# A change to a kernel

A Trainium2 kernel in raw Bass. Each change is traced through the code before it is run; then its result is given, and at the end why.

## The inputs

From the reference program:

~~~python
kernel_name = 'mk_xattn_ffn_d1_seqx_r8_339f2f'
~~~

The reference program's inputs, by name, type and shape:

~~~text
x: float32 [16, 56, 256]
ctx_2048: float32 [16, 1500, 256]
L0_xattn_q_w: float32 [256, 2048]
L0_xattn_q_b: float32 [2048]
L0_xattn_k_w: float32 [256, 2048]
L0_xattn_k_b: float32 [2048]
L0_xattn_v_w: float32 [256, 2048]
L0_xattn_v_b: float32 [2048]
L0_xattn_ki_w: float32 [256, 2048]
L0_xattn_ki_b: float32 [2048]
L0_xattn_vi_w: float32 [256, 2048]
L0_xattn_vi_b: float32 [2048]
L0_xattn_o_w: float32 [2048, 256]
L0_xattn_o_b: float32 [256]
L0_xattn_nq_s: float32 [2048]
L0_xattn_nkt_s: float32 [2048]
L0_xattn_nki_s: float32 [2048]
L0_ffn_router_w: float32 [32, 256]
L0_ffn_expert_bias: float32 [32]
L0_ffn_gate_w: float32 [32, 128, 256]
L0_ffn_up_w: float32 [32, 128, 256]
L0_ffn_down_w: float32 [32, 256, 128]
L0_ffn_shared_gate_w: float32 [128, 256]
L0_ffn_shared_up_w: float32 [128, 256]
L0_ffn_shared_down_w: float32 [256, 128]
~~~

## The kernel

This version passes the check below. Parts that the changes do not touch are left out, as marked.

~~~python
import concourse.bass as bass
from concourse import mybir
from contextlib import ExitStack
F32 = mybir.dt.float32
F32R = mybir.dt.float32r
ACT = mybir.ActivationFunctionType
ALU = mybir.AluOpType
ds = bass.ds
P = 128
B, S, DIM = 16, 56, 256
NC = DIM // P
N = B * S
# ... lines 13 to 15 left out
HS = H * S
HALF = HS // 2
IMG_TILES = -(-N_IMG // P)
TXT_TILES = -(-(L - N_IMG) // P)
TILES = IMG_TILES + TXT_TILES
ROWS = [min(P, N_IMG - P * t) for t in range(IMG_TILES)] + \
       [min(P, L - N_IMG - P * t) for t in range(TXT_TILES)]
LONE = IMG_TILES - 1
# ... lines 24 to 27 left out
TOK = 112
WB = DIM + 2
# ... lines 30 to 32 left out
E, K_TOP, I = 32, 4, 128
ALPHA = 7.0
SMALL = {"qb": 0, "nq": 16, "kb": 32, "nk": 64, "vb": 96, "ob": 128, "end": 130}
# ... lines 36 to 62 left out
def layer_norm(nc, ctx, tag, xT, keep, banks, sem):
    make, sem = sem, lambda n: make(f"{tag}_{n}")
    sums, centred, squared, var, var_eps, rstd, rstd_wide, done = [
        sem(n) for n in ("sums", "centred", "squared", "var", "var_eps", "rstd", "rstd_wide", "done")]
# ... lines 67 to 70 left out
    def tensor(pe, ones, ident, meanwhile=(lambda: None, lambda: None)):
        for half in range(2):
# ... lines 73 to 87 left out
        for i in range(NTOK):
            half, at = divmod(TOK * i, N // 2)
# ... lines 90 to 92 left out
    def vector(dve, meanwhile=(lambda: None, lambda: None)):
        dve.wait_ge(sums, 1)
        for c in range(NC):
            nc.vector.scalar_tensor_tensor(keep(c), wide, -1.0 / DIM, xT[:, c, :].rearrange("p (h n) -> p h n", h=2),
                                           ALU.mult, ALU.add).then_inc(centred, 1)
        meanwhile[0]()
        dve.wait_ge(var, 1)
        nc.vector.tensor_scalar(var_sb[:, :], compact[0:TOK, :], 1.0 / DIM, EPS_LN, ALU.mult, ALU.add)\
# ... lines 101 to 103 left out
        for c in range(NC):
            nc.vector.tensor_tensor(keep(c), keep(c), wide, ALU.mult).then_inc(done, 1)
# ... lines 106 to 113 left out
    return tensor, scalar, vector, pool, done
def build(nc, xT_in, ctx_in, lone_in, qw_in, kw_in, kwb_in, vw_in, small_in, router_in, bias_in, ffn_in, out):
    ctx = ExitStack()
    with ctx:
        def sb(name, shape, dt=F32, stack=ctx):
# ... lines 119 to 125 stand in the diff
        ones = sb("ones", [P, P])
        minus_half = sb("minus_half", [P, 16])
        attn = ExitStack()
        with attn:
            small = sb("small", [P, SMALL["end"]], stack=attn)
# ... lines 131 to 138 left out
            u_stage = sb("u_stage", [P, U_RING, 4, N], stack=attn)
            u_raw = sb("u_raw", [P, 4, HS], stack=attn)
            q_rms_wide = sb("q_rms_wide", [P, N], stack=attn)
            is_safe = sb("is_safe", [1, 1], mybir.dt.int32, attn)
            u_stored = [sem(f"u_stored{i}", attn) for i in range(U_RING)]
            u_dram = nc.dram_tensor("absorbed_queries", [H, P, 4, N], F32, kind="Internal").ap()
# ... lines 145 to 162 left out
def prologue(nc, xT_in, kwb_in, small_in, psum, xT, ident, ones, minus_half, zeros, small, key_scale, bias_high,
             bias_low, v_bias, x_high, x_low, gram_high, gram_low, lin_rows, lin_pick, ones_r, square_w):
    ctx = ExitStack()
    with ctx:
        sb = lambda n, s, dt=F32: ctx.enter_context(nc.sbuf_tensor(n, s, dt))
        spent = []
        def sem(n):
            spent.append(nc.alloc_semaphore(name=n))
            return spent[-1]
# ... lines 172 to 200 left out
        def _(sp):
            sp.dma_start(xT[:, :, :], xT_in).then_inc(x_loaded, 16)
            sp.dma_start(small[:, :], small_in).then_inc(small_loaded, 16)
# ... lines 204 to 208 left out
        def _(gp):
            nc.gpsimd.memset(ident[:, :], 0.0).then_inc(ident_ready, 1)
            nc.gpsimd.memset(ones[:, :], 1.0).then_inc(const_ready, 1)
# ... lines 212 to 221 left out
        def _(pe):
            def gram(heads):
                for h in heads:
                    pe.wait_ge(kw_split, h + 1)
                    for s in range(2):
                        high, low = [x[:, h % 2, s * WB:(s + 1) * WB] for x in (kw_high, kw_low)]
# ... lines 228 to 243 left out
            nc.tensor.matmul(psum[:, 0, 0:2], ones[:, :], bb_cols[:, :], start=True, stop=True).then_inc(cols_wide, 1)
# ... lines 245 to 266 left out
        def _(dve):
            dve.wait_ge(const_ready, 1)
            nc.vector.tensor_copy(ones_r[:, :], ones[:, :])
            nc.vector.tensor_scalar(lin_pick[:, :], ones[:, :], 0.0, None, ALU.mult).then_inc(pick_ready, 1)
            dve.wait_ge(pick_ready, 1)
            for row in (0, 32):
                nc.vector.tensor_copy(lin_pick[row:row + 1, :], ones[row:row + 1, :]).then_inc(pick_ready, 1)
            dve.wait_ge(small_loaded, 16)
            for s in range(2):
                nc.vector.scalar_tensor_tensor(key_scale[:, s, :], nk[:, s, :], float(D) ** -0.5, nq, ALU.mult,
                                               ALU.mult).then_inc(scale_ready, 1)
# ... lines 278 to 281 left out
            nc.vector.tensor_tensor(v_bias[:, :], vb[:, 0, :], vb[:, 1, :], ALU.add).then_inc(scale_ready, 1)
            dve.wait_ge(bias_high_ready, 1)
            nc.vector.tensor_tensor(bias_diagonal[1], bias_cols[:, :, :], bias_diagonal[0].bitcast(F32),
                                    ALU.subtract).then_inc(bias_split, 1)
# ... lines 286 to 289 left out
            def square_weights():
                dve.wait_ge(square_w_zero, 1)
                dve.wait_ge(scale_ready, 2)
                nc.vector.tensor_copy(square_w[:, :, 0], ones[:, 0:H]).then_inc(square_w_ready, 1)
                for h in range(H):
                    nc.vector.tensor_tensor(square_w[:, h, 1 + 2 * h:3 + 2 * h], key_scale[:, :, h], key_scale[:, :, h],
                                            ALU.mult).then_inc(square_w_ready, 1)
            def split(heads):
                for h in heads:
                    dve.wait_ge(kw_high_ready, h + 1)
                    nc.vector.tensor_tensor(kw_low[:, h % 2, :], kw[:, h % KW, :], kw_high[:, h % 2, :].bitcast(F32),
                                            ALU.subtract).then_inc(kw_split, 1)
# ... lines 302 to 311 left out
            nc.vector.tensor_tensor(gram_low[:, :, :, :].rearrange("p s c n -> p (s c) n"),
                                    psum[:, GRAM:GRAM + 4, 0:WB],
                                    gram_high[:, :, :, :].bitcast(F32).rearrange("p s c n -> p (s c) n"),
                                    ALU.subtract).then_inc(gram_split, 1)
# ... lines 316 to 321 left out
            nc.vector.tensor_tensor(lin_low[:, :, 0:DIM], psum[:, 1:3, 0:DIM], lin_rows[:, :, 0:DIM].bitcast(F32),
                                    ALU.subtract).then_inc(lin_ready, 1)
            for s in range(2):
                nc.vector.tensor_tensor(lin_low[:, s, DIM:WB], psum[:, 0, s:s + 1].to_broadcast([P, WB - DIM]),
                                        lin_rows[:, s, DIM:WB].bitcast(F32), ALU.subtract).then_inc(lin_ready, 1)
# ... lines 327 to 329 left out
def project(nc, qw_in, kw_in, psum, ident, minus_half, zeros, small, key_scale, bias_high, bias_low, x_high, x_low,
            square_w, u_dram, beta_dram, u_stage, u_raw, q_rms_wide, is_safe, u_stored, banks_set, first_tiles):
    ctx = ExitStack()
    with ctx:
        sb = lambda n, s, dt=F32: ctx.enter_context(nc.sbuf_tensor(n, s, dt))
        sem = lambda n: ctx.enter_context(nc.semaphore(n))
# ... lines 336 to 373 left out
        def emptied(unit):
            kind = unit[0]
# ... lines 376 to 426 left out
        def sync_stores(sp, s, heads=range(H - U_RING, H)):
# ... lines 428 to 430 left out
        def tensor(pe):
# ... lines 432 to 483 left out
            at = claim(("flip",))
# ... lines 485 to 492 left out
            for half in range(2):
                at = claim(("wide", half))
# ... lines 495 to 502 left out
            at = claim(("flat",))
# ... lines 504 to 572 left out
        def vector(dve):
            V = nc.vector
            def weights_q(h):
                dve.wait_ge(wq_high_ready, h + 1)
                V.tensor_tensor(wq_low[:, h % WRING, :], wq_stage[:, h % LOADS, :],
                                wq_high[:, h % WRING, :].bitcast(F32), ALU.subtract).then_inc(wq_split, 1)
# ... lines 579 to 624 left out
            V.tensor_scalar(q_ms[:, :], sums[:, :, 0], 1.0 / INNER, EPS_RMS, ALU.mult, ALU.add).then_inc(q_ms_ready, 1)
# ... lines 626 to 629 left out
            for step in (1, 2):
                dve.wait_ge(q_rms_ready, 1)
                dve.wait_ge(bound_step, step)
                V.tensor_tensor(bound_sq[:, :], bound_sq[:, :], q_rms[:, :], ALU.mult).then_inc(bound_step, 1)
# ... lines 634 to 644 left out
            V.tensor_tensor(beta[:, :].rearrange("p (h n) -> p h n", h=2), psum[0:2 * H, BETA:BETA + 2, 0:HALF],
                            q_rms_wide[0:2 * H, :].rearrange("p (h n) -> p h n", h=2), ALU.mult).then_inc(beta_ready, 1)
# ... lines 647 to 652 left out
def attend(nc, ctx_in, lone_in, qw_in, kw_in, psum, ident, minus_half, zeros, small, key_scale, bias_high, bias_low, x_high,
# ... lines 654 to 656 left out
    with ctx:
        sb = lambda n, s, dt=F32: ctx.enter_context(nc.sbuf_tensor(n, s, dt))
        spent = []
        def sem(n):
            spent.append(nc.alloc_semaphore(name=n))
            return spent[-1]
# ... lines 663 to 686 left out
        def first_betas(sp, s):
            sp.dma_start(beta_wide[:, s, :].rearrange("p (h q) -> p h q", h=H),
                         beta_rows[s, :, 0:S].partition_broadcast(P)).then_inc(beta_loaded[s], 16)
# ... lines 690 to 711 left out
        def first_low(gp):
            nat = slice(DIM, 2 * DIM)
            for t in range(PREP):
# ... lines 715 to 718 left out
                nc.gpsimd.tensor_tensor(c_twice[:, t, 0:DIM], stage[:, t, nat], c_low[:, t, nat].bitcast(F32),
                                        ALU.add).then_inc(stage_used, 1)
# ... lines 721 to 749 left out
        at = 2 * HS + DIM + 1
# ... lines 751 to 798 left out
        def _(sp):
# ... lines 800 to 804 left out
            def load_rms(it, s, signal):
                sp.dma_start(rms_batch[:, s, :], q_rms_wide[:, ds(S * it, S)]).then_inc(signal, 16)
            def load_u(it, s, signal):
                load_rms(it, s, signal)
                for r in (2 * s, 2 * s + 1):
                    sp.dma_start(u_raw[:, r, :].rearrange("p (h q) -> p h q", h=H),
                                 u_dram[:, :, r, ds(S * it, S)].rearrange("h p q -> p h q")).then_inc(signal, 16)
# ... lines 812 to 814 left out
            def load_beta(it, s):
                sp.dma_start(beta_wide[:, s, :].rearrange("p (h q) -> p h q", h=H),
                             beta_rows[s, :, ds(S * it, S)].partition_broadcast(P)).then_inc(beta_loaded[s], 16)
# ... lines 818 to 954 left out
            with sp.Else():
                for s in range(2):
                    sp.sem_inc(u_loaded[s], 48)
                batches(sp, body_of(True), tail)
        @block.tensor
        def _(pe):
            pe.sem_inc(scores_done, CREDIT["scores_done"])
            pe.sem_inc(av_done, CREDIT["av_done"])
            pe.sem_inc(sum_wide, CREDIT["sum_wide"])
            pe.sem_inc(max_scores, CREDIT["max_scores"])
# ... lines 965 to 1009 left out
            def average(it, u):
# ... lines 1011 to 1015 left out
                first, last_tile = t in (0, IMG_TILES), t in (LONE - 1, TILES - 1)
# ... lines 1017 to 1093 left out
        def _(act):
            act.sem_inc(exp_done, CREDIT["exp_done"])
            act.sem_inc(o_copied, CREDIT["o_copied"])
            act.sem_inc(sum_copied, CREDIT["sum_copied"])
            def copy(out, in_, **kw):
                return nc.scalar.activation(out, in_, ACT.Copy, **kw)
            def prepare(it, t):
# ... lines 1101 to 1105 left out
                copy(c_high[:, k, :], stage[:, st, :]).then_inc(ctx_high, 1)
            def split_u(it, s, half):
# ... lines 1108 to 1111 left out
                copy(u_high[:, 2 * s:2 * s + 2, cols], u_raw[:, 2 * s:2 * s + 2, cols]).then_inc(u_high_ready, 1)
# ... lines 1113 to 1124 left out
            def split_lone(it, half):
                act.wait_ge(lone_summed, 2 * it + half + 1)
                act.wait_ge(scores_done, UNITS * (it - 1) + 2 * LONE + half + 1 + CREDIT["scores_done"])
                copy(lone_high[:, half, :], lone_terms[:, half, :]).then_inc(lone_high_ready, 1)
            def copy_o(it, half):
                act.wait_ge(av_done, AVERAGES * it + averaged(UNITS - 2 + half) + CREDIT["av_done"])
                act.wait_ge(o_stored[TEXT], 32 * it + CREDIT["o_stored"])
                copy(o_raw[:, 2:4, cols_of(half)], psum[:, O + 2 * half:O + 2 * half + 2, 0:HALF]).then_inc(o_copied, 1)
            def copy_sum(it, s, half):
# ... lines 1134 to 1136 left out
                copy(sum_row[0:1, 2 * s + half, :], psum[0:1, GRAM, 0:HALF]).then_inc(sum_copied, 1)
# ... lines 1138 to 1169 left out
            def maxima(it):
                act.wait_ge(max_u_scaled, 2 * (it + 1))
                copy(u_high[:, :, :], u_raw[:, :, :]).then_inc(max_u_high, 1)
                for t in range(TILES):
                    act.wait_ge(max_loaded, 16 * (TILES * it + t + 1))
                    act.wait_ge(max_scores, TILES * it + t + CREDIT["max_scores"])
                    copy(c_high[:, MAX_SLOT, :], stage[:, MAX_SLOT, :]).then_inc(max_high, 1)
# ... lines 1177 to 1183 left out
        def _(dve):
            dve.sem_inc(probs_split, CREDIT["probs_split"])
            dve.sem_inc(sum_added, CREDIT["sum_added"])
            dve.sem_inc(sum_split, CREDIT["sum_split"])
            dve.sem_inc(recip_ready, CREDIT["recip_ready"])
            dve.sem_inc(norm_summed, CREDIT["norm_summed"])
            dve.sem_inc(max_tile_done, CREDIT["max_tile_done"])
# ... lines 1191 to 1229 left out
            def add(it, u):
# ... lines 1231 to 1249 left out
            def terms_of_lone(it, half):
# ... lines 1251 to 1256 left out
                nc.vector.scalar_tensor_tensor(terms, u_raw[:, 1, cols_of(half)], lone_keys[:, ds(NC * it + 1, 1)],
                                               terms, ALU.mult, ALU.add).then_inc(lone_summed, 1)
# ... lines 1259 to 1300 left out
            def maxima(it):
# ... lines 1302 to 1307 left out
                for t in range(TILES):
# ... lines 1309 to 1313 left out
                    nc.vector.tensor_tensor(max_twice[:, 0:DIM], stage[:, MAX_SLOT, nat],
                                            c_low[:, MAX_SLOT, nat].bitcast(F32), ALU.add).then_inc(max_terms, 1)
                    dve.wait_ge(max_terms, T + 1)
                    dve.wait_ge(max_scores, T + 1 + CREDIT["max_scores"])
                    nc.vector.tensor_tensor_reduce(out=junk[:, :], in0=psum[:, GRAM, 0:DIM + 1], in1=max_twice,
                                                   scale=1.0 / INNER, scalar=EPS_RMS, op0=ALU.mult,
                                                   op1=ALU.add, accum_out=max_ms[:, one]).then_inc(max_summed, 1)
# ... lines 1321 to 1336 left out
                    dve.sem_inc(max_tile_done, 1)
                dve.wait_ge(max_summed, TILES * (it + 1))
                nc.vector.tensor_tensor(max_inverse, max_ms, max_root, ALU.mult).then_inc(max_steps, 1)
# ... lines 1340 to 1349 left out
                nc.vector.tensor_scalar(negative, max_cols, -1.0, None, ALU.mult).then_inc(max_found, 1)
# ... lines 1351 to 1368 left out
        def _(gp):
            gp.sem_inc(stage_used, CREDIT["stage_used"])
            gp.sem_inc(o_scaled, CREDIT["o_scaled"])
            gp.sem_inc(lone_split, CREDIT["lone_split"])
# ... lines 1373 to 1381 left out
            def twice(it, t):
# ... lines 1383 to 1386 left out
                if t == LONE:
                    nc.gpsimd.tensor_tensor(lone_row[:, :], stage[:, st, 0:DIM]
                                            .rearrange("p (c n) -> p c n", c=NC)[:, :, 0],
                                            zeros[:, :].to_broadcast([P, NC]), ALU.add).then_inc(lone_copied, 1)
                nat = slice(DIM, 2 * DIM)
                nc.gpsimd.tensor_tensor(c_twice[:, slot(t, TWICE_RING), 0:DIM], stage[:, st, nat],
                                        c_low[:, k, nat].bitcast(F32), ALU.add).then_inc(stage_used, 1)
            def scale_rows(s, heads, rms):
                at = u_raw[:, 2 * s:2 * s + 2, heads.start * S:heads.stop * S].rearrange("p r (h q) -> p r h q", q=S)
                wide = rms.unsqueeze(1).unsqueeze(1).to_broadcast([P, 2, heads.stop - heads.start, S])
                return nc.gpsimd.tensor_tensor(at, at, wide, ALU.mult)
            def scale_u(it, s, half):
                if half == 0:
                    gp.wait_ge(u_loaded[s], 48 * (it + 1))
                scale_rows(s, slice(8 * half, 8 * half + 8), rms_batch[:, s, :]).then_inc(u_scaled, 1)
            def scale_first(s, half):
                gp.wait_ge(u_loaded[s], 48)
                scale_rows(s, slice(8 * half, 8 * half + 8), q_rms_wide[:, 0:S]).then_inc(u_scaled, 1)
            def first_rows(heads, n):
                at = slice(heads.start * S, heads.stop * S)
                raw, high, low = [x[:, 0:2, at] for x in (u_raw, u_high, u_low)]
                scale_rows(IMAGE, heads, q_rms_wide[:, 0:S]).then_inc(first_split, 1)
                gp.wait_ge(first_split, n + 1)
                nc.gpsimd.tensor_copy(high, raw).then_inc(first_split, 1)
                gp.wait_ge(first_split, n + 2)
                nc.gpsimd.tensor_tensor(low, raw, high.bitcast(F32), ALU.subtract).then_inc(first_split, 1)
# ... lines 1413 to 1418 left out
            def split_lone(it, half):
                gp.wait_ge(lone_high_ready, 2 * it + half + 1)
                nc.gpsimd.tensor_tensor(lone_low[:, half, :], lone_terms[:, half, :], lone_high[:, half, :].bitcast(F32),
                                        ALU.subtract).then_inc(lone_split, 1)
            def scale_o(it, s, half):
# ... lines 1424 to 1430 left out
                at = o_raw[:, 2 * s:2 * s + 2, cols]
                nc.gpsimd.tensor_tensor(at, at, recip_wide[:, s, cols].unsqueeze(1).to_broadcast([P, 2, HALF]),
                                        ALU.mult).then_inc(o_scaled, 1)
# ... lines 1434 to 1465 left out
            def maxima(it):
                gp.wait_ge(max_u_loaded, 16 * 8 * (it + 1))
                for s in range(2):
                    scale_rows(s, slice(0, H), rms_batch[:, s, :]).then_inc(max_u_scaled, 1)
# ... lines 1470 to 1482 left out
            gp.sem_inc(u_scaled, 2)
            gp.sem_inc(u_high_ready, 2)
            gp.sem_inc(u_split, 2)
# ... lines 1486 to 1494 left out
def outputs(nc, vw_in, psum, xT, zeros, small, v_bias, o_dram, spent):
    ctx = ExitStack()
    with ctx:
        sb = lambda n, s, dt=F32: ctx.enter_context(nc.sbuf_tensor(n, s, dt))
        sem = lambda n: ctx.enter_context(nc.semaphore(n))
        LOADS, RING, OW_RING, VCOLS, WCOLS = 4, 2, 3, 3 * DIM, 2 * DIM
# ... lines 1501 to 1594 left out
        def _(dve):
# ... lines 1596 to 1601 left out
            def average(n):
                dve.wait_ge(o_high_ready, n + 1)
                V.tensor_tensor(o_low[:, n % RING, :, :], o_stage[:, n % LOADS, :, :],
                                o_high[:, n % RING, :, :].bitcast(F32), ALU.subtract).then_inc(o_split, 1)
            def take(n):
                h = n // 2
                dve.wait_ge(v_high_ready, n + 1)
                V.scalar_tensor_tensor(v_low[:, n % RING, :], psum[:, V_BANK + n % 4, 0:HALF], v_bias[:, h:h + 1],
                                       v_high[:, n % RING, :].bitcast(F32), ALU.add, ALU.subtract).then_inc(v_split, 1)
# ... lines 1611 to 1620 left out
            for half in range(2):
                dve.wait_ge(y_done, 2 * (H - 1) + half + 1)
                for c in range(NC):
                    at = xT[:, c, half * HALF:(half + 1) * HALF]
                    V.scalar_tensor_tensor(at, psum[:, Y + 2 * half + c, 0:HALF],
                                           small[:, SMALL["ob"] + c:SMALL["ob"] + c + 1], at, ALU.add, ALU.add)\
# ... lines 1627 to 1629 left out
        def _(gp):
            nc.clear_and_free_semaphores(spent)
            for h in range(H):
                gp.wait_ge(vw_high_ready, h + 1)
                nc.gpsimd.tensor_tensor(vw_low[:, h % RING, :], v_stage[:, h % LOADS, 0:WCOLS],
                                        vw_high[:, h % RING, :].bitcast(F32), ALU.subtract)
                gp.wait_ge(ow_high_ready, h + 1)
                nc.gpsimd.tensor_tensor(ow_low[:, h % OW_RING, :], v_stage[:, h % LOADS, WCOLS:VCOLS],
                                        ow_high[:, h % OW_RING, :].bitcast(F32), ALU.subtract).then_inc(w_split, 1)
def experts(nc, router_in, bias_in, ffn_in, out, probs_dram, psum, xT, ident, ones, minus_half):
    ctx = ExitStack()
    with ctx:
        sb = lambda n, s, dt=F32: ctx.enter_context(nc.sbuf_tensor(n, s, dt))
        sem = lambda n: ctx.enter_context(nc.semaphore(n))
        RT = N // P
# ... lines 1645 to 1650 stand in the diff
        e_bias = sb("e_bias", [P, E])
        logit, absolute, u, w, lnw, big, small, mask, score = [
            sb(n, [P, RT, E]) for n in ("logit", "absolute", "exp_abs", "one_plus", "ln_one_plus", "log1p_big",
                                        "log1p_small", "mask", "score")]
        ranked, picked = sb("ranked", [P, RT, E + 4]), sb("picked", [P, RT, E + 4])
# ... lines 1656 to 1662 stand in the diff
        gate, gated, scaled_gate, up, h = [sb(n, [P, 2, N // 2]) for n in ("gate", "gated", "scaled_gate", "up", "h")]
        h_high, h_low = sb("h_high", [P, 2, N // 2], F32R), sb("h_low", [P, 2, N // 2], F32R)
        HN = N // 2
        DOWN, GATE_UP = 0, 4
        router_loaded, x_high_ready, x_split = (
            sem("router_loaded"), sem("ffn_x_high_ready"), sem("ffn_x_split"))
        logits_done, chain, act_chain = sem("logits_done"), sem("router_chain"), sem("router_act")
# ... lines 1670 to 1676 stand in the diff
                             "h_high_ready", "h_split", "down_done")]
        out_ready = sem("out_ready")
        ln_pe, ln_act, ln_dve, ln_pool, ln_done = layer_norm(
            nc, ctx, "ln2", xT, lambda c: xn[:, c, :].rearrange("p (h n) -> p h n", h=2), psum[:, 0:3, :], sem)
        block = ctx.enter_context(nc.Block())
        def triples(eng, body):
            body(0, True)
            with eng.Fori(1, (E + 1) // RING) as k:
                body(k, False)
        @block.sync
        def _(sp):
            def load_weights(e, i):
                sp.wait_ge(w_split, e - RING + 1 + credit["w_split"])
                sp.dma_start(w_stage[:, i, :], ffn_in[ds(e, 1), :, :].rearrange("a p n -> p (a n)"))\
# ... lines 1691 to 1702 stand in the diff
            def body(k, first):
# ... lines 1704 to 1710 stand in the diff
                sp.wait_ge(out_ready, c + 1)
                sp.dma_start(out[:, c, :], xT[:, c, :]).then_inc(out_stored, 16)
# ... lines 1713 to 1727 stand in the diff
            triples(gp, body)
        @block.tensor
        def _(pe):
            pe.sem_inc(down_done, credit["down_done"])
            def three(out, high, low, rhigh, rlow, start, stop):
                nc.tensor.matmul(out, high, rhigh, start=start, stop=False)
                nc.tensor.matmul(out, high, rlow, start=False, stop=False)
                return nc.tensor.matmul(out, low, rhigh, start=False, stop=stop)
            ln_pe(pe, ones, ident)
            pe.wait_ge(router_loaded, 32)
            pe.wait_ge(ln_done, NC)
            for i in range(RT):
                for c in range(NC):
                    last = nc.tensor.matmul(psum[:, 3, i * E:(i + 1) * E], xn[:, c, i * P:(i + 1) * P],
# ... lines 1742 to 1744 left out
            def gate_up(k, j):
                i, half, v = j // 2, j % 2, 2 * RING * k + j
                if half == 0:
                    pe.wait_ge(w_split, RING * k + i + 1 + credit["w_split"])
                pe.wait_ge(up_clipped, v - 1 + credit["clipped"])
                for m in range(2):
                    for c in range(NC):
                        cols = slice(m * DIM + c * P, m * DIM + (c + 1) * P)
                        r = slice(half * HN, (half + 1) * HN)
                        last = three(psum[:, GATE_UP + 2 * half + m, 0:HN], w_high[:, i, cols], w_low[:, i, cols],
                                     x_high[:, c, r], x_low[:, c, r], c == 0, c == NC - 1)
# ... lines 1756 to 1786 stand in the diff
                down((E + 1) // RING - 1, j, False, True)
        @block.scalar
        def _(act):
            copy = lambda out, in_: nc.scalar.activation(out, in_, ACT.Copy)
            def split(e, i, k_loads):
                act.wait_ge(w_loaded[i], 16 * k_loads)
                act.wait_ge(down_done, 2 * (e - RING + 1) + credit["down_done"])
                copy(w_high[:, i, :], w_stage[:, i, :]).then_inc(w_high_ready, 1)
            ln_act(act)
            split(0, 0, 1)
            for c in range(NC):
                act.wait_ge(ln_done, c + 1)
                copy(x_high[:, c, :], xn[:, c, :]).then_inc(x_high_ready, 1)
            act.wait_ge(chain, 2)
            nc.scalar.activation(u[:, :, :], absolute[:, :, :], ACT.Exp, scale=-1.0).then_inc(act_chain, 1)
            act.wait_ge(chain, 3)
            nc.scalar.activation(lnw[:, :, :], w[:, :, :], ACT.Ln).then_inc(act_chain, 1)
            act.wait_ge(chain, SOFTPLUS_STEPS)
            nc.scalar.activation(score[:, :, :], big[:, :, :], ACT.Sqrt).then_inc(act_chain, 1)
            def silu(v, half):
# ... lines 1807 to 1827 stand in the diff
            high(2 * (E + 1) - 1, 1)
# ... lines 1829 to 1835 stand in the diff
                dve.wait_ge(w_high_ready, e + 1)
                V.tensor_tensor(w_low[:, i, :], w_stage[:, i, :], w_high[:, i, :].bitcast(F32), ALU.subtract)\
                    .then_inc(w_split, 1)
            def clip(v, half):
                dve.wait_ge(gate_up_done, v + 1)
                V.tensor_scalar(gate[:, half, :], psum[:, GATE_UP + 2 * half, 0:HN], ALPHA, -ALPHA, ALU.min, ALU.max)\
# ... lines 1842 to 1848 stand in the diff
                V.tensor_tensor(x_low[:, c, :], xn[:, c, :], x_high[:, c, :].bitcast(F32), ALU.subtract)\
                    .then_inc(x_split, 1)
            steps = [0]
            def link(ins):
                steps[0] += 1
                ins.then_inc(chain, 1)
                dve.wait_ge(chain, steps[0])
            dve.wait_ge(logits_done, 1)
            link(V.tensor_copy(logit[:, :, :], psum[:, 3, 0:RT * E].rearrange("p (t e) -> p t e", t=RT)))
            link(V.scalar_tensor_tensor(absolute[:, :, :], logit[:, :, :], -1.0, logit[:, :, :], ALU.mult, ALU.max))
            dve.wait_ge(act_chain, 1)
            link(V.tensor_scalar(w[:, :, :], u[:, :, :], 1.0, None, ALU.add))
# ... lines 1861 to 1886 stand in the diff
            link(V.memset(top[:, :, K_TOP:8], -1e30))
            for t in range(RT):
                V.match_replace(picked[:, t, :], top[:, t, :], ranked[:, t, :], -3e38)
            link(V.memset(mask[:, :, :], 0.0))
            link(V.tensor_tensor(mask[:, :, :], picked[:, :, 0:E], ranked[:, :, 0:E], ALU.is_lt))
            link(V.tensor_tensor(score[:, :, :], score[:, :, :], mask[:, :, :], ALU.mult))
            link(V.tensor_reduce(p_sum[:, :], score[:, :, :], mybir.AxisListType.X, ALU.add))
            link(V.tensor_scalar(p_sum[:, :], p_sum[:, :], 1e-20, None, ALU.add))
            link(V.reciprocal(p_rec[:, :], p_sum[:, :]))
            link(V.tensor_tensor(probs[:, :, :], score[:, :, :], p_rec[:, :].unsqueeze(2).to_broadcast([P, RT, E]),
                                 ALU.mult))
            assert steps[0] == ROUTER_STEPS - 2, steps
            split(1, 1)
# ... lines 1900 to 1906 stand in the diff
                V.tensor_tensor(h[:, half, :], up[:, half, :], scaled_gate[:, half, :], ALU.mult).then_inc(h_ready, 1)
            def low(v, half):
                dve.wait_ge(h_high_ready, v + 1)
                V.tensor_tensor(h_low[:, half, :], h[:, half, :], h_high[:, half, :].bitcast(F32), ALU.subtract)\
                    .then_inc(h_split, 1)
            def body(k, first):
                for j in range(2 * RING):
                    v = 2 * RING * k + j
                    if j % 2 == 1 and not (first and j == 1):
# ... lines 1916 to 1924 stand in the diff
            multiply(v, 1)
            low(v, 1)
            dve.wait_ge(down_done, 2 * (E + 1) + credit["down_done"])
            for c in range(NC):
# ... lines 1929 to 1936 stand in the diff
    x = np.asarray(a["x"]).reshape(N, DIM)
    context = np.asarray(a["ctx_2048"])
    tiles = np.zeros((B, TILES, P, DIM), np.float32)
    start = 0
    for t, n in enumerate(ROWS):
# ... lines 1942 to 1949 left out
    f = {k[len("L0_ffn_"):]: np.asarray(v) for k, v in a.items() if k.startswith("L0_ffn_")}
    by_head = lambda w: w.reshape(NC, P, H, D).transpose(2, 1, 0, 3).reshape(H, P, DIM)
    flipped = lambda w: w.reshape(DIM, H, D).transpose(1, 2, 0)
    row = lambda v: v.reshape(H, D).T
    small = np.concatenate([row(g["q_b"]), row(g["nq_s"]), row(g["ki_b"]), row(g["k_b"]), row(g["nki_s"]),
# ... lines 1955 to 1962 stand in the diff
        "xT": chunks(x.T), "ctx": packed,
        "lone": context[:, N_IMG - 1].reshape(B, NC, P).transpose(2, 0, 1).reshape(P, B * NC), "qw": by_head(g["q_w"]),
        "kw": np.concatenate([flipped(g["ki_w"]), flipped(g["k_w"])], axis=2),
        "kwb": np.concatenate([x for w, b in (("ki_w", "ki_b"), ("k_w", "k_b"))
                               for x in (flipped(g[w]), g[b].reshape(H, D, 1), g[b].reshape(H, D, 1))], axis=2),
        "vw": np.concatenate([by_head(g["vi_w"]), by_head(g["v_w"]), g["o_w"].reshape(H, D, DIM)], axis=2),
        "small": small, "router": chunks(f["router_w"].T), "bias": f["expert_bias"][None], "ffn": ffn,
    }
def kernel(**inputs):
# ... lines 1972 to 1976 left out
    args = [nc.dram_tensor(k, v.shape, mybir.dt.from_np(v.dtype), kind="ExternalInput").ap()
            for k, v in arrays.items()]
    out = nc.dram_tensor("outT", (P, NC, N), F32, kind="ExternalOutput").ap()
# ... lines 1980 to 1982 left out
~~~

## The check

Each version is built for the chip and then run in the instruction-level simulator with its race detector on. The run must end, and the outputs must be finite and agree with the reference within bounds. A version can fail by a data race, a semaphore race, a deadlock, NaN or inf, wrong values, a read of memory that it has not written, or a refusal by the build. The simulator fills memory that was never written with NaN and refuses most reads of bytes that still belong to an earlier tile.

## Change 1, to the kernel above

~~~diff
--- before.py
+++ after.py
@@ -119,7 +119,7 @@
             return stack.enter_context(nc.sbuf_tensor(name, shape, dt))
         def sem(name, stack=ctx):
             return stack.enter_context(nc.semaphore(name))
-        probs_dram = nc.dram_tensor("probs_by_expert", [E + 1, N], F32, kind="Internal").ap()
+        probs_dram = nc.dram_tensor("probs_by_expert", [E, N], F32, kind="Internal").ap()
         psum = ctx.enter_context(nc.psum_tensor("psum", [P, 8, 512], F32))
         xT = sb("xT", [P, NC, N])
         ident = sb("ident", [P, P])
@@ -1645,6 +1645,7 @@
         RING = 3
         WCOLS = 3 * DIM
         credit = {"w_split": RING, "scaled": 2 * RING, "down_done": 2 * RING, "h_split": 2, "clipped": 2}
+        SHARED = 2
         xn = sb("ffn_xn", [P, NC, N])
         x_high, x_low = sb("ffn_x_high", [P, NC, N], F32R), sb("ffn_x_low", [P, NC, N], F32R)
         router = sb("router", [P, NC, E])
@@ -1656,7 +1657,7 @@
         top = sb("top", [P, RT, 8])
         p_sum, p_rec = sb("chosen_sum", [P, RT]), sb("chosen_rec", [P, RT])
         probs = sb("router_probs", [P, RT, E])
-        probs_T = sb("probs_T", [E + 1, N])
+        probs_T = sb("probs_T", [E, N])
         w_stage = sb("e_stage", [P, RING, WCOLS])
         w_high, w_low = sb("e_high", [P, RING, WCOLS], F32R), sb("e_low", [P, RING, WCOLS], F32R)
         p_wide = sb("p_wide", [P, RING, N])
@@ -1670,7 +1671,7 @@
         flipped, probs_stored, out_stored = sem("flipped"), sem("probs_stored"), sem("out_stored")
         w_loaded = [sem(f"e_loaded{i}") for i in range(RING)]
         p_loaded = [sem(f"p_loaded{i}") for i in range(RING)]
-        p_first, p_first_copied = sem("p_first"), sem("p_first_copied")
+        shared_ready, shared_split = sem("shared_ready"), sem("shared_split")
         w_high_ready, w_split = sem("e_high_ready"), sem("e_split")
         gate_up_done, gate_clipped, up_clipped, silu_done, scaled, h_ready, h_high_ready, h_split, down_done = [
             sem(n) for n in ("gate_up_done", "gate_clipped", "up_clipped", "silu_done", "gate_scaled", "h_ready",
@@ -1691,12 +1692,13 @@
                     .then_inc(w_loaded[i], 16)
             def load_probs(e, i):
                 sp.wait_ge(scaled, 2 * (e - RING + 1) + credit["scaled"])
-                sp.dma_start(p_wide[:, i, :], probs_dram[ds(e, 1), :].partition_broadcast(P))\
+                sp.dma_start(p_wide[:, i, :], probs_dram[ds(e - 1, 1), :].partition_broadcast(P))\
                     .then_inc(p_loaded[i], 16)
             sp.dma_start(router[:, :, :], router_in).then_inc(router_loaded, 16)
             sp.dma_start(e_bias[:, :], bias_in.partition_broadcast(P)).then_inc(router_loaded, 16)
             load_weights(0, 0)
             load_weights(1, 1)
+            load_weights(2, 2)
             sp.wait_ge(chain, ROUTER_STEPS)
             sp.dma_start(probs_dram, probs_T[:, :]).then_inc(probs_stored, 16)
             sp.wait_ge(probs_stored, 16)
@@ -1704,7 +1706,8 @@
                 for i in range(RING):
                     if not (first and i == 0):
                         load_probs(RING * k + i, i)
-                    load_weights(RING * k + i + 2, (i + 2) % RING)
+                    if not (first and i == 0):
+                        load_weights(RING * k + i + 2, (i + 2) % RING)
             triples(sp, body)
             sp.wait_ge(w_loaded[(E + 2) % RING], 16 * ((E + 2) // RING + 1))
             for c in range(NC):
@@ -1713,15 +1716,23 @@
             sp.wait_ge(out_stored, 16 * NC)
         @block.gpsimd
         def _(gp):
-            gp.sem_inc(scaled, credit["scaled"])
+            gp.sem_inc(scaled, credit["scaled"] + SHARED)
             ln_pool(gp, minus_half)
+            for half in range(SHARED):
+                gp.wait_ge(silu_done, half + 1)
+                gp.wait_ge(up_clipped, half + 1 + credit["clipped"])
+                nc.gpsimd.tensor_tensor(h[:, half, :], up[:, half, :], gated[:, half, :], ALU.mult)\
+                    .then_inc(shared_ready, 1)
+            for half in range(SHARED):
+                gp.wait_ge(h_high_ready, half + 1)
+                nc.gpsimd.tensor_tensor(h_low[:, half, :], h[:, half, :], h_high[:, half, :].bitcast(F32), ALU.subtract)\
+                    .then_inc(shared_split, 1)
             def body(k, first):
                 for j in range(2 * RING):
                     i, half, v = j // 2, j % 2, 2 * RING * k + j
-                    if first and i == 0:
-                        gp.wait_ge(p_first_copied, half + 1)
-                    else:
-                        gp.wait_ge(p_loaded[i], 16 * (k + 1 - int(i == 0)))
+                    if first and j < SHARED:
+                        continue
+                    gp.wait_ge(p_loaded[i], 16 * (k + 1 - int(i == 0)))
                     gp.wait_ge(silu_done, v + 1)
                     nc.gpsimd.tensor_tensor(scaled_gate[:, half, :], gated[:, half, :],
                                             p_wide[:, i, half * HN:(half + 1) * HN], ALU.mult).then_inc(scaled, 1)
@@ -1756,31 +1767,38 @@
                 last.then_inc(gate_up_done, 1)
             def down(k, j, start, stop):
                 i, half, v = j // 2, j % 2, 2 * RING * k + j
-                pe.wait_ge(h_split, v + 1 + credit["h_split"])
+                if start and j < SHARED:
+                    pe.wait_ge(shared_split, j + 1)
+                else:
+                    pe.wait_ge(h_split, v + 1 + credit["h_split"])
                 for c in range(NC):
                     cols = slice(2 * DIM + c * P, 2 * DIM + (c + 1) * P)
                     last = three(psum[:, DOWN + 2 * half + c, 0:HN], w_high[:, i, cols], w_low[:, i, cols],
                                  h_high[:, half, :], h_low[:, half, :], start, stop)
                 last.then_inc(down_done, 1)
-            for j in range(2):
+            for j in range(3):
                 gate_up(0, j)
             pe.wait_ge(chain, ROUTER_STEPS - 2)
             for i in range(RT):
                 last = nc.tensor.transpose(psum[0:E, i // 4, (i % 4) * P:(i % 4 + 1) * P], probs[:, i, :],
                                            ident[:, :])
             last.then_inc(flipped, 1)
+            gate_up(0, 3)
             pe.wait_ge(chain, ROUTER_STEPS)
-            for half in range(2):
-                nc.tensor.matmul(psum[:, 2 + half, 0:HN], ones[0:1, :], probs_T[0:1, half * HN:(half + 1) * HN],
-                                 start=True, stop=True).then_inc(p_first, 1)
-            pe.wait_ge(p_first_copied, 2)
+            for j in range(SHARED):
+                down(0, j, True, False)
+            for j in range(4, 2 * RING):
+                gate_up(0, j)
+            for j in range(SHARED, 2 * RING - 2):
+                down(0, j, False, False)
             def body(k, first):
+                if first:
+                    return
                 for j in range(2 * RING):
-                    if not (first and j < 2):
-                        gate_up(k, j)
+                    gate_up(k, j)
                     if j >= 2:
-                        down(k, j - 2, first and j < 4, False)
-                    elif not first:
+                        down(k, j - 2, False, False)
+                    else:
                         down(k - 1, 2 * RING - 2 + j, False, False)
             triples(pe, body)
             for j in (4, 5):
@@ -1807,21 +1825,19 @@
                 act.wait_ge(gate_clipped, v + 1)
                 act.wait_ge(scaled, v - 1 + credit["scaled"])
                 nc.scalar.activation(gated[:, half, :], gate[:, half, :], ACT.Silu).then_inc(silu_done, 1)
-            def high(v, half):
-                act.wait_ge(h_ready, v + 1)
+            def high(v, half, wait_shared=False):
+                if wait_shared:
+                    act.wait_ge(shared_ready, half + 1)
+                else:
+                    act.wait_ge(h_ready, v + 1)
                 act.wait_ge(down_done, v - 1 + credit["down_done"])
                 copy(h_high[:, half, :], h[:, half, :]).then_inc(h_high_ready, 1)
             def body(k, first):
                 for j in range(2 * RING):
                     v = 2 * RING * k + j
                     silu(v, j % 2)
-                    if first and j == 1:
-                        for half in range(2):
-                            act.wait_ge(p_first, half + 1)
-                            copy(p_wide[:, 0, half * HN:(half + 1) * HN], psum[:, 2 + half, 0:HN])\
-                                .then_inc(p_first_copied, 1)
                     if not (first and j == 0):
-                        high(v - 1, (j - 1) % 2)
+                        high(v - 1, (j - 1) % 2, first and j - 1 < SHARED)
                     if j % 2 == 0:
                         split(RING * k + j // 2 + 1, (j // 2 + 1) % RING, k + 1 + (j // 2 + 1) // RING)
             triples(act, body)
@@ -1829,7 +1845,8 @@
         @block.vector
         def _(dve):
             dve.sem_inc(w_split, credit["w_split"])
-            dve.sem_inc(h_split, credit["h_split"])
+            dve.sem_inc(h_split, credit["h_split"] + SHARED)
+            dve.sem_inc(h_ready, SHARED)
             dve.sem_inc(up_clipped, credit["clipped"])
             V = nc.vector
             def split(e, i):
@@ -1842,7 +1859,6 @@
                     .then_inc(gate_clipped, 1)
                 V.tensor_scalar(up[:, half, :], psum[:, GATE_UP + 2 * half + 1, 0:HN], ALPHA, -ALPHA, ALU.min,
                                 ALU.max).then_inc(up_clipped, 1)
-            V.memset(probs_T[E:E + 1, :], 1.0)
             ln_dve(dve, (lambda: split(0, 0), lambda: None))
             for c in range(NC):
                 dve.wait_ge(x_high_ready, c + 1)
@@ -1861,26 +1877,23 @@
             link(V.tensor_scalar(big[:, :, :], w[:, :, :], -1.0, 1e-30, ALU.add, ALU.max))
             link(V.reciprocal(mask[:, :, :], big[:, :, :]))
             link(V.tensor_tensor(big[:, :, :], mask[:, :, :], u[:, :, :], ALU.mult))
+            link(V.tensor_scalar(small[:, :, :], u[:, :, :], 1 / 5, None, ALU.mult))
+            for term in (-1 / 4, 1 / 3, -1 / 2, 1.0):
+                link(V.scalar_tensor_tensor(small[:, :, :], small[:, :, :], term, u[:, :, :], ALU.add, ALU.mult))
             dve.wait_ge(act_chain, 2)
             link(V.tensor_tensor(big[:, :, :], big[:, :, :], lnw[:, :, :], ALU.mult))
-            link(V.tensor_scalar(small[:, :, :], u[:, :, :], 1 / 5, -1 / 4, ALU.mult, ALU.add))
-            for term in (1 / 3, -1 / 2, 1.0):
-                link(V.tensor_tensor(small[:, :, :], small[:, :, :], u[:, :, :], ALU.mult))
-                link(V.tensor_scalar(small[:, :, :], small[:, :, :], term, None, ALU.add))
-            link(V.tensor_tensor(small[:, :, :], small[:, :, :], u[:, :, :], ALU.mult))
-            link(V.tensor_scalar(mask[:, :, :], u[:, :, :], 1 / 64, None, ALU.is_lt))
             link(V.tensor_tensor(small[:, :, :], small[:, :, :], big[:, :, :], ALU.subtract))
-            link(V.tensor_tensor(small[:, :, :], small[:, :, :], mask[:, :, :], ALU.mult))
+            link(V.scalar_tensor_tensor(small[:, :, :], u[:, :, :], 1 / 64, small[:, :, :], ALU.is_lt, ALU.mult))
             link(V.tensor_tensor(small[:, :, :], small[:, :, :], big[:, :, :], ALU.add))
             link(V.scalar_tensor_tensor(big[:, :, :], logit[:, :, :], 0.0, small[:, :, :], ALU.max, ALU.add))
             assert steps[0] == SOFTPLUS_STEPS, steps
             link(V.memset(ranked[:, :, E:E + 4], -1e30))
+            clip(0, 0)
             dve.wait_ge(router_loaded, 32)
             dve.wait_ge(act_chain, 3)
             link(V.tensor_tensor(ranked[:, :, 0:E], score[:, :, :], e_bias[:, :].unsqueeze(1).to_broadcast([P, RT, E]),
                                  ALU.add))
-            for j in range(2):
-                clip(j, j)
+            clip(1, 1)
             for t in range(RT):
                 V.max(top[:, t, :], ranked[:, t, 0:E])
             link(V.memset(small[:, :, :], 0.0))
@@ -1900,7 +1913,9 @@
             dve.wait_ge(flipped, 1)
             link(V.tensor_copy(probs_T[0:E, 0:4 * P], psum[0:E, 0, 0:4 * P]))
             link(V.tensor_copy(probs_T[0:E, 4 * P:N], psum[0:E, 1, 0:N - 4 * P]))
-            def multiply(v, half):
+            def multiply(v, half, after_shared=False):
+                if after_shared:
+                    dve.wait_ge(shared_split, half + 1)
                 dve.wait_ge(scaled, v + 1 + credit["scaled"])
                 dve.wait_ge(up_clipped, v + 1 + credit["clipped"])
                 dve.wait_ge(h_split, v - 1 + credit["h_split"])
@@ -1916,9 +1931,8 @@
                         split(RING * k + j // 2 + 1, (j // 2 + 1) % RING)
                     if not (first and j < 2):
                         clip(v, j % 2)
-                    if not (first and j == 0):
-                        multiply(v - 1, (j - 1) % 2)
-                    if not (first and j == 0):
+                    if not (first and j - 1 < SHARED):
+                        multiply(v - 1, (j - 1) % 2, first and j - 1 < 2 * SHARED)
                         low(v - 1, (j - 1) % 2)
             triples(dve, body)
             v = 2 * (E + 1) - 1
@@ -1929,8 +1943,8 @@
                 at = xT[:, c, :].rearrange("p (h n) -> p h n", h=2)
                 acc = psum[:, DOWN:DOWN + 4, 0:HN].rearrange("p (h c) n -> p h c n", h=2)[:, :, c, :]
                 V.tensor_tensor(at, at, acc, ALU.add).then_inc(out_ready, 1)
-SOFTPLUS_STEPS = 20
-ROUTER_STEPS = 33
+SOFTPLUS_STEPS = 16
+ROUTER_STEPS = 29
 def _layouts(a):
     import numpy as np
     chunks = lambda w: w.reshape(NC, P, -1).transpose(1, 0, 2)
@@ -1955,8 +1969,8 @@
                             row(g["nkt_s"]), row(g["vi_b"]), row(g["v_b"]), g["o_b"].reshape(NC, P).T], axis=1)
     up_T = lambda w: w.reshape(-1, I, NC, P).transpose(0, 3, 2, 1).reshape(-1, P, DIM)
     ffn = np.zeros((E + 3, P, 3 * DIM), np.float32)
-    for at, gate, up, down in ((slice(0, E), f["gate_w"], f["up_w"], f["down_w"]),
-                               (slice(E, E + 1), f["shared_gate_w"][None], f["shared_up_w"][None],
+    for at, gate, up, down in ((slice(1, E + 1), f["gate_w"], f["up_w"], f["down_w"]),
+                               (slice(0, 1), f["shared_gate_w"][None], f["shared_up_w"][None],
                                 f["shared_down_w"][None])):
         ffn[at] = np.concatenate([up_T(gate), up_T(up), down.transpose(0, 2, 1)], axis=2)
     return {
~~~

### Trace

1. Hunks in order.
 - `probs_dram`, `probs_T`: E+1 rows become E.
 - `SHARED = 2`; semaphores `shared_ready` and `shared_split` replace `p_first` and `p_first_copied`.
 - SP: `load_probs` reads row e-1; `load_weights(2, 2)` moves ahead of the loop.
 - Pool: `scaled` starts at 6+2=8; Pool forms `h = up*gated` and `h_low` for v=0,1.
 - PE: three `gate_up` calls come early, the fourth after the transposes, and the first trip is written out; the `ones` matmuls into banks 2 and 3 go.
 - ACT: the `p_wide` copies go; `high(0)` and `high(1)` wait on `shared_ready`.
 - DVE: `h_split` starts at 4 and `h_ready` at 2; the memset of row E goes; the softplus is shortened; `clip(0, 0)` moves earlier; `multiply` and `low` are skipped for v=0,1.
 - Constants become 16 and 29; the host puts the shared expert at row 0.

2. Rows and shapes. Experts sit at 1..32, and `ds(e - 1, 1)` with e=1..32 gives rows 0..31 of 32. The transposes fill `psum[0:E, 0:2]` and two copies write all N columns of `probs_T[0:E]`, so every row the store reads has been written. Row E is no longer read, so the memset is not missed.

3. Softplus. The new start `u/5` followed by `(small+term)*u` for -1/4, 1/3, -1/2, 1 gives the same polynomial. The old stretch had 1+6+1+1=9 links before the subtraction, the new one has 5, and the masked multiply remains one link as `(u < 1/64)*small`. Four links fewer: 20 to 16 and 33 to 29. The ACT waits on `chain` 2 and 3 refer to earlier links and hold.

4. Does the early PE work deadlock? `gate_up(0,2)` has v=2, i=1 and waits `w_split` >= 3+1+1=5, which is DVE's `split(1, 1)`. That needs `w_high_ready` >= 2 from ACT's `split(1)`, which follows `silu(0)`, which needs `gate_clipped` 1 from the moved `clip(0, 0)`. That clip needs only `gate_up_done` 1. The chain runs forward. `gate_up(0,4)` needs `w_split` 6, that is DVE's j=3 split after `clip(2)`; ACT reaches `split(2)` after `silu(2)` and `high(1)`, both reachable. `gate_up(0,5)` needs `up_clipped` 6, which is `clip(3)`. No cycle.

5. Counts of the pre-credited semaphores. `multiply(2)` waits `scaled` >= 9: 8 plus Pool's v=2. `high(2)` waits `h_ready` >= 3: 2 plus `multiply(2)`. `down(0,2)` waits `h_split` >= 5: 4 plus `low(2)`. A middle trip, v=20, needs `scaled` 27: 8 plus the 19 increments of v=2..20. The last, v=65, needs 72: 8+64. All agree.

6. Is `gated[:,0]` overwritten while Pool reads it? `silu(2)` waits `scaled` >= 7, already met by 8, so that wait no longer protects. But ACT runs `high(0, 0, True)` at j=1, with `act.wait_ge(shared_ready, half + 1)`, before `silu(2)` at j=2. Likewise `high(1)` precedes `silu(3)`. That line closes it.

7. `h` and `h_low`. `multiply(2)` writes `h[:,0]` and waits `shared_split` 1, after Pool's last read. `low(2)` writes `h_low[:,0]` after `h_high_ready` 3, and `high(2)` waited `down_done` >= 7, after `down(0,0)` read it. Half 1 is the same with one more. Closed.

8. PSUM and weights. `down(0,0)` opens banks 0 and 1 after `chain` 29, so the DVE copies of the transposes have ended. ACT's `split(3)` into slot 0 waits `down_done` >= 8, after both shared downs. SP's `load_weights(2, 2)` waits `w_split` >= 3, met by the credit, into a fresh slot. `p_wide[:,0]` is first loaded for e=3 with `p_loaded[0]` at 16, as k=1 expects. Nothing wrong.

9. Is `up[:,0]` overwritten while Pool reads it? Pool's reader is `nc.gpsimd.tensor_tensor(h[:, half, :], up[:, half, :], gated[:, half, :], ALU.mult)`, which starts once `silu_done` >= 1 and signals only `shared_ready`. The next writer is DVE's `clip(2, 0)`. Formerly the j=1 step ran `multiply(0)` first, on DVE itself, and then `low(0)`, whose wait for `h_high_ready` 1 follows ACT's `high(0)` and so `multiply(0)`'s own `h_ready`; that wait separated the accesses. Now j=0 and j=1 do nothing of the kind in the first trip, and at j=2 `clip(2)` is the first operation.

10. What does `clip(2)` know? Its own wait is `gate_up_done` >= 3. `gate_up(0,2)` waits `w_split` 5 and `up_clipped` >= 3; the latter is `clip(0)`, not its reader. Before the loop DVE waits `w_high_ready` 2 in `split(1, 1)`, which puts ACT past `silu(0)`, so the overwrite of `gate[:,0]` is covered by ACT's strict FIFO. DVE also waits `flipped`, and PE's transposes wait only on `gate_up` and `chain`. ACT's `high(0)`, the first holder of `shared_ready`, comes after `split(1)`, so `w_high_ready` 2 does not carry it. PE's wait on `shared_split` comes after `flipped` and after `gate_up(0,2)`.

11. Could Pool's credit carry the order? `scaled` at 8 is raised before `ln_pool`, ahead of the read. No other printed wait brings Pool's progress to DVE before j=2; `multiply(2, ..., True)` waits `shared_split` only at j=3, after `clip(2)` has written. For half 1, `clip(3)` follows DVE's `split(2)`, whose `w_high_ready` 3 comes after ACT's `high(1)` and so after `shared_ready` 2. Only half 0 is open.

12. Weighing. Engines synchronise only through semaphores, as the Trainium skill's architecture page says, so Pool's read of `up[:,0]` for v=0 and DVE's write in `clip(2)` are unordered. In time Pool may often finish first, during the probability copies, but no chain proves it. Counts, shapes and values hold, so the forecast is a race report on `up`.

Verdict before the run: it fails with a data race (chance of passing: 12 in 100).

### Result

The version failed with a data race.

~~~text
RaceCondition: Single-core race (core 0)
WRITE(up) without proper synchronization with prior op READ(up) which is Pool instruction #923, but this WRITE is only synchronized with Pool instructions through #922.
Prior Instruction I-11516 :  PL TensorTensor wait:S[up_clipped]>=3 out=[dt.float32@h_set:[[896, 128], [1, 448]]] in=[dt.float32@up_set:[[896, 128], [1, 448]], dt.float32@gated_set:[[896, 128], [1, 448]]] op=AluOpType.mult  update:S[shared_ready]++1
Current Instruction I-12197 : DVE TensorScalarPtr out=[dt.float32@up_set:[[896, 128], [1, 448]]] in=[dt.float32@psum_set+2560:[[4096, 128], [1, 448]], 7, -7] op0=AluOpType.min reverse0=False op1=AluOpType.max reverse1=False apply_transpose=False is_tensor_scalar_addr=False is_scalar_tensor_tensor=False is_tensor_tensor_scan=False negate_second_output=False  update:S[up_clipped]++1
~~~

## Trying a fix

Step 9 found this fault. The READ(up), Pool #923 (I-11516), is the shared multiply of half 0, signalling only `shared_ready`; the WRITE(up), DVE I-12197, is `clip(2, 0)`, ordered only through Pool #922. DVE must wait for `shared_ready` before that write.

~~~diff
--- before.py
+++ after.py
@@ -1930,4 +1930,6 @@
                     if j % 2 == 1 and not (first and j == 1):
                         split(RING * k + j // 2 + 1, (j // 2 + 1) % RING)
+                    if first and SHARED <= j < 2 * SHARED:
+                        dve.wait_ge(shared_ready, j - SHARED + 1)
                     if not (first and j < 2):
                         clip(v, j % 2)
~~~

DVE waits for `shared_ready` 1 before `clip(2)` and 2 before `clip(3)`, so Pool's reads of both halves of `up` end first. Pool needs only `clip(0)`, `clip(1)` and ACT's first two `silu` calls, all reachable before these waits, so no cycle appears. Both increments come from Pool in order, and no total changes. The remaining risk is a second fault among the new shared handoffs that this race hid, though their printed counts agree. Chance of passing: 88 in 100.

The patched version passed the check.

The run shows that both waits fit the protocol, and the race detector reported no further race; it was not run on a chip. The patch cures the fault. The forecast's "Pool needs only `clip(0)`, `clip(1)`" leaves out `ln_pool`, which is ahead on Pool's queue, and ACT's `split(1)` between the two `silu` calls; both are reachable. At j=2 the wait also stands ahead of the `gate` write, which is already ordered and does not need it; between `clip`'s two writes it would cover `up` alone. At j=3 it repeats an order already implied.

## Why change 1 failed

Engines synchronise only through semaphores, and unsynced access to the same memory is a real hazard, as the Trainium skill's architecture page says. Before the change `multiply` on DVE read `up` for v=0 ahead of `clip(2)`, with `low(0)`'s wait for `h_high_ready` between them; the change moved that reader to Pool. A chip could thus form the shared expert's `h` from the next expert's `up`; how often timing would expose it was not run.

The trace in hindsight. Step 9 decided it, with the moved reader and the first trip in which "at j=2 `clip(2)` is the first operation". Steps 10 and 11 then ruled out every other path from Pool to DVE. Step 9 leaves out the reader's other wait, `up_clipped` >= 3, which the message prints; it orders the read after `clip(0)` and does nothing against `clip(2)`.

Recounted and holding: chain totals 16 and 29, `scaled` 27 at v=20 and 72 at v=65, `down_done` 8 for `split(3)`.

Step 11's claim that half 1 is already ordered through `w_high_ready` 3 follows from the code. The patched version does not test it, since its j=3 wait orders half 1 directly. Step 12's "In time Pool may often finish first" is a guess about timing, not run.

To carry over. When a buffer's reader moves to another engine, the waits that ordered the read before the old engine's next write may no longer cover it. Check that the buffer's next writer is ordered after the new reader's completion, by a direct wait or through other waits, before it overwrites the buffer.
